# A change to a kernel

A Trainium2 kernel in Tile for eight cores. Each change is traced through the code before it is run; then its result is given, and at the end why.

## The inputs

From the reference program:

~~~python
kernel_name = 'mk_conv_seq_d2_conv_nchw256_r2_99af2b'
~~~

The reference program's inputs, by name, type and shape, before any split over the cores:

~~~text
x: bfloat16 [16, 128, 32, 32]
L0_conv_conv_w: bfloat16 [128, 128]
L0_conv_bn_gamma: bfloat16 [128]
L0_conv_bn_beta: bfloat16 [128]
L0_conv_convW_w: bfloat16 [128, 256, 3, 3]
L0_conv_convW_b: bfloat16 [128]
L0_conv_bnW_gamma: bfloat16 [128]
L0_conv_bnW_beta: bfloat16 [128]
L1_conv_W: bfloat16 [128, 128]
L1_conv_b: bfloat16 [128]
~~~

## The kernel

This version passes the check below.

~~~python
from concourse import bass, mybir
from concourse.libnrt import PhysicalAddress, logical_to_physical_core_id, get_dma_mask_from_physical
ALU = mybir.AluOpType
ACT = mybir.ActivationFunctionType
AX = mybir.AxisListType
BF = mybir.dt.bfloat16
F32 = mybir.dt.float32
POOL = mybir.EngineType.Pool
G = [list(range(8))]
NEG = -1.0e30
W36 = 36
WV = 34
KO = [4, 0, 1, 2, 3, 5, 6, 7, 8]
ROUNDS = [(0, 0, 16), (1, 0, 16), (2, 0, 16), (3, 0, 8), (3, 8, 16)]
def input_shard_spec():
    return {"x": (("core_a", "core_b", "hbm"), None, None, None)}
def _mask_count(m):
    return bin(m).count("1")
def kernel(tc, ins, outs):
    nc = tc.nc
    with tc.sbuf_pool(name="sb", bufs=1) as sb, tc.psum_pool(name="cv", bufs=1) as cvp, tc.psum_pool(name="rot", bufs=4) as rot:
        with tc.manual_schedule():
            _body(tc, nc, ins, outs[0], sb, cvp, rot)
def _body(tc, nc, ins, out, sb, cvp, rot):
    V, S, P, T = nc.vector, nc.scalar, nc.gpsimd, nc.tensor
    x = ins["x"]
    ov = out[:, :, :, :].rearrange("b c h w -> c b (h w)")
    def tl(shape, dt, name):
        return sb.tile(shape, dt, name=name)
    xin = [tl([128, 32, 32], BF, f"xin{i}") for i in range(2)]
    wxn = tl([128, 128, 9], BF, "wxn")
    wrn = tl([128, 128, 9], BF, "wrn")
    cwn = tl([128, 128], BF, "cwn")
    l1n = tl([128, 128], BF, "l1n")
    vecs = {n: tl([128, 1], BF, n) for n in ("g2", "g1", "be1", "be2", "b1")}
    b1f = tl([128, 1], F32, "b1f")
    be2f = tl([128, 1], F32, "be2f")
    ident = tl([128, 128], BF, "ident")
    diag = tl([128, 128], BF, "diag")
    sg = tl([128, 1], F32, "sg")
    g2a = tl([128, 1], F32, "g2a")
    gh = tl([128, 1], F32, "gh")
    bh = tl([128, 1], F32, "bh")
    eps1 = tl([128, 1], F32, "eps1")
    eps2 = tl([128, 1], F32, "eps2")
    dum = tl([128, 512], BF, "dum")
    dsc = tl([128, 1], F32, "dsc")
    wx = tl([128, 9, 128], BF, "wx")
    wr = tl([128, 9, 128], BF, "wr")
    cw = tl([128, 2, 128], BF, "cw")
    l1 = tl([128, 128], BF, "l1")
    lohi = tl([128, 2, 2, 512], BF, "lohi")
    junk = tl([128, 512], BF, "junk")
    junkv = tl([128, 512], BF, "junkv")
    st1 = tl([128, 2, 4], F32, "st1")
    bst = tl([128, 4, 6], F32, "bst")
    mv = tl([128, 4, 2], F32, "mv")
    sta1 = tl([128, 8, 8], F32, "sta1")
    tot1 = tl([128, 8], F32, "tot1")
    c1 = tl([128, 6, 4], F32, "c1")
    sbz = [tl([128, 4, 256], BF, f"sbz{i}") for i in range(2)]
    pq = [tl([128, 4, 256], BF, f"pq{i}") for i in range(2)]
    rt = [tl([128, 32, 32], BF, f"rt{i}") for i in range(2)]
    yp = [tl([128, 34, W36], BF, f"yp{i}") for i in range(2)]
    st2 = tl([128, 2, 5], F32, "st2")
    sta2 = tl([128, 8, 10], F32, "sta2")
    c2 = tl([128, 8], F32, "c2")
    med = [tl([128, 32, 2, 16], BF, f"med{i}") for i in range(2)]
    mr = [tl([128, r1 - r0, 32], BF, f"mr{n}") for n, (c, r0, r1) in enumerate(ROUNDS)]
    rr = [tl([128, 32 * (r1 - r0)], BF, f"rr{n}") for n, (c, r0, r1) in enumerate(ROUNDS)]
    oc = [tl([128, 32 * (r1 - r0)], BF, f"oc{n}") for n, (c, r0, r1) in enumerate(ROUNDS)]
    bigS = [tl([128, 3, 32 * (r1 - r0)], BF, f"bigS{n}") for n, (c, r0, r1) in enumerate(ROUNDS)]
    bigX = [tl([128, 4, 32 * (r1 - r0)], BF, f"bigX{n}") for n, (c, r0, r1) in enumerate(ROUNDS)]
    cv = [cvp.tile([128, 16, 32], F32, name=f"cv{c}") for c in range(4)]
    def vec(eng, key, name):
        eng.dma_start(out=vecs[key][:], in_=ins[name][:].rearrange("(p f) -> p f", f=1))
    cww = ins["L0_conv_convW_w"][:, :, :, :].rearrange("o i kh kw -> o (i kh kw)")
    xs = x[:, :, :, :].rearrange("b c h w -> b c (h w)")
    nc.sync.dma_start(out=wxn[:].rearrange("p a b -> p (a b)"), in_=cww[:, 1152:2304])
    vec(S, "g2", "L0_conv_bnW_gamma")
    nc.sync.dma_start(out=xin[0][:].rearrange("p h w -> p (h w)"), in_=xs[0])
    S.dma_start(out=cwn[:], in_=ins["L0_conv_conv_w"][:, :])
    nc.sync.dma_start(out=xin[1][:].rearrange("p h w -> p (h w)"), in_=xs[1])
    vec(S, "g1", "L0_conv_bn_gamma")
    nc.sync.dma_start(out=wrn[:].rearrange("p a b -> p (a b)"), in_=cww[:, 0:1152])
    vec(S, "be1", "L0_conv_bn_beta")
    pid = nc.sync.partition_id()
    V.memset(dsc[:], 1.0)
    V.memset(dum[:].bitcast(mybir.dt.uint32), 0)
    V.memset(eps1[:], 4.0e-5)
    V.memset(eps2[:], 1.0e-5)
    S.activation(dsc[:], dsc[:], ACT.Sqrt)
    P.memset(ident[:], 0.0)
    P.affine_select(out=ident[:], in_=ident[:], compare_op=ALU.not_equal, fill=1.0, base=0,
                    pattern=[[-1, 128]], channel_multiplier=1)
    for i in range(2):
        P.memset(yp[i][:, 0:34:33, :], NEG)
        P.memset(yp[i][:, 1:33, 16:18], NEG)
    vec(P, "be2", "L0_conv_bnW_beta")
    vec(P, "b1", "L1_conv_b")
    P.dma_start(out=l1n[:], in_=ins["L1_conv_W"][:, :])
    wps = rot.tile([128, 512], F32, name="wps", tag="rot")
    for k in range(6):
        T.matmul(wps[:], dum[:, 0:128], dum[:], start=True, stop=True)
    V.tensor_scalar(sg[:], vecs["g2"][:], 0.0, 2.0, ALU.is_ge, ALU.mult)
    V.tensor_scalar(sg[:], sg[:], -1.0, None, ALU.add)
    V.tensor_scalar(diag[:], ident[:], sg[:, 0:1], None, ALU.mult)
    def transposes(pairs):
        ps = rot.tile([128, 4, 128], F32, name="tps", tag="rot")
        for j, (s, rhs) in enumerate(pairs):
            T.matmul(ps[:, j, :], s, rhs[:], start=True, stop=True)
        return ps
    def taps(c, src, w, first, last, a=0, b=16):
        i, h = divmod(c, 2)
        for n, k in enumerate(KO):
            dh, dw = k // 3 - 1, k % 3 - 1
            r0, r1 = max(16 * h + a, -dh), min(16 * h + b, 32 - dh)
            q0, q1 = max(0, -dw), min(32, 32 - dw)
            T.matmul(cv[c][:, r0 - 16 * h:r1 - 16 * h, q0:q1], w[:, n, :],
                     src[i][:, r0 + dh:r1 + dh, q0 + dw:q1 + dw],
                     start=(first and n == 0), stop=(last and n == 8))
    ps0 = transposes([(wxn[:, :, k], diag) for k in KO[0:4]])
    ps1 = transposes([(wxn[:, :, k], diag) for k in KO[4:8]])
    ps2 = transposes([(wxn[:, :, 8], diag), (cwn[:, :], ident)])
    S.activation(wx[:, 0:4, :], ps0[:], ACT.Copy)
    V.tensor_copy(wx[:, 4:8, :], ps1[:])
    S.activation(wx[:, 8:9, :], ps2[:, 0:1, :], ACT.Copy)
    S.activation(cw[:, 0, :], ps2[:, 1, :], ACT.Copy)
    S.activation(cw[:, 1, :], ps2[:, 1, :], ACT.Copy, scale=-1.0)
    for i in range(2):
        xr = xin[i][:].rearrange("p (r two) w -> p two r w", two=2)
        for t, op in ((0, ALU.add), (1, ALU.subtract)):
            V.tensor_tensor(lohi[:, t, i, :].rearrange("p (r w) -> p r w", w=32), xr[:, 0], xr[:, 1], op)
    V.tensor_scalar(gh[:], vecs["g1"][:], 0.5, None, ALU.mult)
    V.tensor_scalar(bh[:], vecs["be1"][:], 0.5, None, ALU.mult)
    V.tensor_scalar(g2a[:], vecs["g2"][:], sg[:, 0:1], 1.0e-20, ALU.mult, ALU.max)
    taps(0, xin, wx, True, False)
    z = []
    for s in range(4):
        zb = rot.tile([128, 2, 256], F32, name="z", tag="rot")
        t, neg = divmod(s, 2)
        lv = lohi[:, t].rearrange("p i (f two) -> p two (i f)", two=2)
        zf = zb[:].rearrange("p i f -> p (i f)")
        T.matmul(zf, cw[:, 0, :], lv[:, 0], start=True, stop=False)
        T.matmul(zf, cw[:, neg, :], lv[:, 1], start=False, stop=True)
        z.append(zb)
    def zf(s):
        return z[s][:].rearrange("p i f -> p (i f)")
    S.activation(junk[:], zf(1), ACT.Copy, scale=1.0 / 512, accum_out=st1[:, 0, 1:2])
    S.activation(junk[:], zf(1), ACT.Square, scale=512.0 ** -0.5, accum_out=st1[:, 1, 1:2])
    for s in (0, 2, 3):
        V.bn_stats(bst[:, s, :], zf(s))
    for s in (0, 2, 3):
        V.bn_aggr(mv[:, s, :], bst[:, s, :])
    V.tensor_copy(st1[:, 0, 0:4:2], mv[:, 0:4:2, 0])
    V.tensor_copy(st1[:, 0, 3:4], mv[:, 3, 0:1])
    for s in (0, 2, 3):
        V.scalar_tensor_tensor(st1[:, 1, s:s + 1], mv[:, s, 0:1], mv[:, s, 0:1], mv[:, s, 1:2], ALU.mult, ALU.add)
    shared = [sta1[:], sta2[:]] + [b[:] for b in bigS] + [b[:] for b in bigX]
    with tc.collective(replica_groups=G, shared_outs=shared, sems=2 + 2 * len(ROUNDS)) as cc:
        sems = cc.sems
        inc = cc.remote_dma_broadcast_einops(sta1[:], st1[:].rearrange("p a b -> p (a b)"), remote_sem=sems[0], repeat="R p f -> S p R f")
        cc.wait_inc(sems[0], inc, acquire=[sta1[:]])
        taps(1, xin, wx, True, False)
        taps(2, xin, wx, True, False)
        taps(3, xin, wx, True, False)
        V.tensor_reduce(tot1[:], sta1[:].rearrange("p r f -> p f r"), AX.X, ALU.add)
        V.tensor_tensor(c1[:, 0, :], tot1[:, 0:4], tot1[:, 0:4], ALU.mult)
        V.tensor_scalar(c1[:, 4, :], tot1[:, 0:4], gh[:, 0:1], -0.125, ALU.mult, ALU.mult)
        V.scalar_tensor_tensor(c1[:, 1, :], tot1[:, 4:8], 8.0, c1[:, 0, :], ALU.mult, ALU.subtract)
        V.tensor_scalar(c1[:, 1, :], c1[:, 1, :], 0.0, None, ALU.max)
        S.activation(c1[:, 2, :], c1[:, 1, :], ACT.Sqrt, bias=eps1[:, 0:1], scale=1.0 / 64)
        V.reciprocal(c1[:, 2, :], c1[:, 2, :])
        V.tensor_scalar(c1[:, 3, :], c1[:, 2, :], gh[:, 0:1], None, ALU.mult)
        for s in range(4):
            V.scalar_tensor_tensor(c1[:, 5, s:s + 1], c1[:, 2, s:s + 1], c1[:, 4, s:s + 1], bh[:], ALU.mult, ALU.add)
        for i in range(2):
            for s in range(3):
                S.activation(sbz[i][:, s, :], z[s][:, i, :], ACT.Relu, bias=c1[:, 5, s:s + 1], scale=c1[:, 3, s:s + 1])
            V.tensor_scalar(sbz[i][:, 3, :], z[3][:, i, :], c1[:, 3, 3:4], c1[:, 5, 3:4], ALU.mult, ALU.add)
            V.tensor_scalar(sbz[i][:, 3, :], sbz[i][:, 3, :], 0.0, None, ALU.max)
            V.tensor_tensor(pq[i][:, 0:2, :], sbz[i][:, 0:2, :], sbz[i][:, 2:4, :], ALU.add)
            V.tensor_tensor(pq[i][:, 2:4, :], sbz[i][:, 0:2, :], sbz[i][:, 2:4, :], ALU.subtract)
            rv = rt[i][:].rearrange("p (k rp) (j cp) -> p rp k j cp", rp=2, cp=2)
            pv = pq[i][:].rearrange("p (rp t) (k j) -> p rp t k j", rp=2, j=16)
            for rp in range(2):
                V.tensor_tensor(rv[:, rp, :, :, 0], pv[:, rp, 0], pv[:, rp, 1], ALU.add)
                V.tensor_tensor(rv[:, rp, :, :, 1], pv[:, rp, 0], pv[:, rp, 1], ALU.subtract)
        ps0 = transposes([(wrn[:, :, k], diag) for k in KO[0:4]])
        ps1 = transposes([(wrn[:, :, k], diag) for k in KO[4:8]])
        ps2 = transposes([(wrn[:, :, 8], diag), (l1n[:, :], ident)])
        S.activation(wr[:, 0:4, :], ps0[:], ACT.Copy)
        S.activation(wr[:, 4:8, :], ps1[:], ACT.Copy)
        S.activation(wr[:, 8:9, :], ps2[:, 0:1, :], ACT.Copy)
        S.activation(l1[:], ps2[:, 1, :], ACT.Copy)
        V.tensor_copy(be2f[:], vecs["be2"][:])
        V.tensor_copy(b1f[:], vecs["b1"][:])
        mt = {}
        def median(i, k0, k1, sfx):
            y = yp[i]
            n = k1 - k0
            for nm, sh in (("lo", [128, n, WV]), ("hi", [128, n, WV]), ("mn", [128, n, 2, WV]), ("mx", [128, n, 2, WV]),
                           ("md", [128, n, 2, WV]), ("tt", [128, n, 2, WV]), ("tp", [128, 2 * n, 16]), ("tq", [128, 2 * n, 16]),
                           ("ml", [128, 2 * n, 16]), ("mh", [128, 2 * n, 16]), ("p", [128, 2 * n, 2, 16]), ("q", [128, 2 * n, 2, 16]),
                           ("f", [128, 2 * n, 2, 16]), ("g", [128, 2 * n, 2, 16]), ("tm", [128, 2 * n, 2, 16])):
                mt[nm] = tl(sh, BF, nm + sfx)
            m = dict(mt)
            rows = y[:, 1 + 2 * k0:1 + 2 * k1, :].rearrange("p (k t) w -> p k t w", t=2)
            u0 = y[:, 2 * k0:2 * k0 + 1, :]
            u = bass.AP(u0.tensor, u0.offset, [list(u0.ap[0]), [2 * W36, n], [3 * W36, 2], [1, WV]])
            lob = m["lo"][:].unsqueeze(2).broadcast_to([128, n, 2, WV])
            hib = m["hi"][:].unsqueeze(2).broadcast_to([128, n, 2, WV])
            def cols(t, a, b):
                return m[t][:].rearrange("p k t w -> p (k t) w")[:, :, a:b]
            def third(t):
                a = m[t][:]
                return bass.AP(a.tensor, a.offset + 17, [list(a.ap[0]), [WV, 2 * n], [-16, 2], [1, 16]])
            def bc(t):
                return m[t][:].unsqueeze(2).broadcast_to([128, 2 * n, 2, 16])
            tt = V.tensor_tensor
            MN, MX = ALU.min, ALU.max
            tt(m["lo"][:], rows[:, :, 0, 0:WV], rows[:, :, 1, 0:WV], MN); yield
            tt(m["hi"][:], rows[:, :, 0, 0:WV], rows[:, :, 1, 0:WV], MX); yield
            tt(m["mn"][:], lob, u, MN); yield
            tt(m["tt"][:], hib, u, MN); yield
            tt(m["mx"][:], hib, u, MX); yield
            tt(m["md"][:], lob, m["tt"][:], MX); yield
            tt(m["tp"][:], cols("mn", 0, 16), cols("mn", 18, 34), MX); yield
            tt(m["tq"][:], cols("mx", 0, 16), cols("mx", 18, 34), MN); yield
            tt(m["p"][:], bc("tp"), third("mn"), MX); yield
            tt(m["q"][:], bc("tq"), third("mx"), MN); yield
            tt(m["mh"][:], cols("md", 0, 16), cols("md", 18, 34), MX); yield
            tt(m["ml"][:], cols("md", 0, 16), cols("md", 18, 34), MN); yield
            tt(m["tm"][:], bc("mh"), third("md"), MN); yield
            tt(m["f"][:], m["p"][:], m["q"][:], MX); yield
            tt(m["tm"][:], bc("ml"), m["tm"][:], MX); yield
            tt(m["g"][:], m["p"][:], m["q"][:], MN); yield
            tt(m["f"][:], m["f"][:], m["tm"][:], MN); yield
            tt(med[i][:, 2 * k0:2 * k1], m["g"][:], m["f"][:], MX); yield
        def run(g, n=99):
            for _ in range(n):
                if next(g, 0) == 0:
                    return
        EV = [(0, 0, 16), (1, 0, 16), (2, 0, 16), (3, 0, 8), (3, 8, 16)]
        def evict(n):
            c, a, b = EV[n]
            i, h = divmod(c, 2)
            dst = yp[i][:, 1 + 16 * h + a:1 + 16 * h + b, :]
            ypv = dst.rearrange("p r (t j) -> p r j t", t=2)[:, :, 0:16, :]
            S.activation(ypv, cv[c][:, a:b].rearrange("p r (j t) -> p r j t", t=2), ACT.Copy, accum_out=st2[:, 0, n:n + 1])
            S.activation(junk[:, 0:32 * (b - a)], cv[c][:, a:b].rearrange("p r w -> p (r w)"), ACT.Square, scale=128.0, accum_out=st2[:, 1, n:n + 1])
        for c, a, b in EV:
            taps(c, rt, wr, False, b == 16, a, b)
        for n in range(5):
            evict(n)
        m0, m1, m2, m3, m4 = median(0, 0, 7, "a"), median(0, 7, 16, "b"), median(1, 0, 7, "c"), median(1, 7, 12, "d"), median(1, 12, 16, "e")
        run(m0)
        run(m1, 8)
        inc = cc.remote_dma_broadcast_einops(sta2[:], st2[:].rearrange("p a b -> p (a b)"), remote_sem=sems[1], repeat="R p f -> S p R f")
        cc.wait_inc(sems[1], inc, acquire=[sta2[:]])
        run(m1)
        V.tensor_reduce(c2[:, 0:2], sta2[:].rearrange("p r (t c) -> p t r c", t=2), AX.XY, ALU.add)
        V.scalar_tensor_tensor(c2[:, 2:3], c2[:, 0:1], c2[:, 0:1], c2[:, 1:2], ALU.mult, ALU.min)
        V.tensor_scalar(c2[:, 4:5], c2[:, 0:1], g2a[:, 0:1], -1.0 / 16384, ALU.mult, ALU.mult)
        V.tensor_tensor(c2[:, 3:4], c2[:, 1:2], c2[:, 2:3], ALU.subtract)
        S.activation(c2[:, 5:6], c2[:, 3:4], ACT.Sqrt, bias=eps2[:, 0:1], scale=1.0 / 16384 ** 2)
        V.reciprocal(c2[:, 5:6], c2[:, 5:6])
        V.tensor_tensor(c2[:, 6:7], c2[:, 5:6], g2a[:], ALU.mult)
        V.scalar_tensor_tensor(c2[:, 7:8], c2[:, 5:6], c2[:, 4:5], be2f[:], ALU.mult, ALU.add)
        a2, b2 = c2[:, 6:7], c2[:, 7:8]
        run(m2)
        run(m3)
        run(m4)
        def mact(n):
            c, r0, r1 = ROUNDS[n]
            i, h = divmod(c, 2)
            S.activation(mr[n][:].rearrange("p r (j t) -> p r t j", t=2), med[i][:, 16 * h + r0:16 * h + r1], ACT.Relu, bias=b2, scale=a2)
        def ract(n):
            c, r0, r1 = ROUNDS[n]
            S.activation(rr[n][:].rearrange("p (r w) -> p r w", w=32), cv[c][:, r0:r1], ACT.Relu, bias=b2, scale=a2)
        pss = {}
        def mm(n):
            sz = rr[n].shape[1]
            ps = rot.tile([128, 512], F32, name="l1ps", tag="rot")
            T.matmul(ps[:, 0:sz], ident[:], rr[n][:], start=True, stop=False)
            T.matmul(ps[:, 0:sz], l1[:], mr[n][:].rearrange("p r w -> p (r w)"), start=False, stop=True)
            pss[n] = ps[:, 0:sz]
        def ev(n):
            S.activation(oc[n][:], pss[n], ACT.Identity, bias=b1f[:, 0:1])
        def send(n):
            sS, sX = sems[2 + 2 * n], sems[3 + 2 * n]
            for arm in tc.SwitchCoreId([POOL], n=512):
                rank = arm.logical % 8
                dst = logical_to_physical_core_id(arm.logical - rank, arm.node_id_4)
                if rank == 0:
                    tot = [0, 0]
                    for r in range(1, 8):
                        p = logical_to_physical_core_id(arm.logical + r, arm.node_id_4)
                        m = get_dma_mask_from_physical(p, dst)
                        tot[r >= 4] += _mask_count(m)
                    cc.wait_inc(sS, tot[0], acquire=[bigS[n][:]])
                    cc.wait_inc(sX, tot[1], acquire=[bigX[n][:]])
                else:
                    m = get_dma_mask_from_physical(int(arm) % 128, dst)
                    pa = PhysicalAddress.from_phys(dst, node_id=arm.node_id_4)
                    o = bigS[n][:, rank - 1, :] if rank < 4 else bigX[n][:, rank - 4, :]
                    cc.remote_dma(o, oc[n][:], remote_sem=(sS if rank < 4 else sX),
                                  pid=pa.pnc, routing_id=pa.rid, dma_engine_mask=m)
        N = len(ROUNDS)
        mact(0)
        ract(0)
        mm(0)
        ract(1)
        ev(0)
        send(0)
        for n in range(1, N):
            mact(n)
            mm(n)
            if n + 1 < N:
                ract(n + 1)
            ev(n)
            send(n)
    with tc.If(pid == 0):
        for n in range(N):
            c, r0, r1 = ROUNDS[n]
            i, h = divmod(c, 2)
            fs = slice(512 * h + 32 * r0, 512 * h + 32 * r1)
            nc.sync.dma_start(out=ov[:, i, fs], in_=oc[n][:])
            nc.sync.dma_start(out=ov[:, 2 + i:8:2, fs], in_=bigS[n][:])
            nc.sync.dma_start(out=ov[:, 8 + i:16:2, fs], in_=bigX[n][:])
~~~

## The check

Each version is built for the chip and then run in the instruction-level simulator with its race detector on. The run must end, and the outputs must be finite and agree with the reference within bounds. A version can fail by a data race, a semaphore race, a deadlock, NaN or inf, wrong values, a read of memory that it has not written, or a refusal by the build. The simulator fills memory that was never written with NaN and refuses most reads of bytes that still belong to an earlier tile. Tile gives a tile its slot at its first write; tiles of one tag take their slots in the order in which the code first writes them, while other ready work may be reordered; a deadlock over slots is found when the kernel is built.

## Change 1, to the kernel above

~~~diff
--- before.py
+++ after.py
@@ -11,14 +11,16 @@
 W36 = 36
 WV = 34
 KO = [4, 0, 1, 2, 3, 5, 6, 7, 8]
-ROUNDS = [(0, 0, 16), (1, 0, 16), (2, 0, 16), (3, 0, 8), (3, 8, 16)]
+ROUNDS = [(0, 0, 6), (0, 6, 14), (1, 0, 14), (1, 14, 24), (0, 14, 32), (1, 24, 32)]
+BANKS = [(0, 0, 16), (0, 16, 32), (1, 0, 16), (1, 16, 24), (1, 24, 32)]
+I16 = mybir.dt.int16
 def input_shard_spec():
     return {"x": (("core_a", "core_b", "hbm"), None, None, None)}
 def _mask_count(m):
     return bin(m).count("1")
 def kernel(tc, ins, outs):
     nc = tc.nc
-    with tc.sbuf_pool(name="sb", bufs=1) as sb, tc.psum_pool(name="cv", bufs=1) as cvp, tc.psum_pool(name="rot", bufs=4) as rot:
+    with tc.sbuf_pool(name="sb", bufs=1) as sb, tc.psum_pool(name="cv", bufs=1) as cvp, tc.psum_pool(name="rot", bufs=3) as rot:
         with tc.manual_schedule():
             _body(tc, nc, ins, outs[0], sb, cvp, rot)
 def _body(tc, nc, ins, out, sb, cvp, rot):
@@ -61,17 +63,21 @@
     sbz = [tl([128, 4, 256], BF, f"sbz{i}") for i in range(2)]
     pq = [tl([128, 4, 256], BF, f"pq{i}") for i in range(2)]
     rt = [tl([128, 32, 32], BF, f"rt{i}") for i in range(2)]
-    yp = [tl([128, 34, W36], BF, f"yp{i}") for i in range(2)]
+    yp = tl([128, 68, W36], BF, "yp")
+    med = tl([128, 66, 2, 16], BF, "med")
+    km = tl([128, 18, WV], I16, "km")
+    kt = tl([128, 18, WV], I16, "kt")
+    kmed = tl([128, 16, 2, 16], I16, "kmed")
+    kmm = tl([128, 16, 2, 16], I16, "kmm")
     st2 = tl([128, 2, 5], F32, "st2")
     sta2 = tl([128, 8, 10], F32, "sta2")
     c2 = tl([128, 8], F32, "c2")
-    med = [tl([128, 32, 2, 16], BF, f"med{i}") for i in range(2)]
-    mr = [tl([128, r1 - r0, 32], BF, f"mr{n}") for n, (c, r0, r1) in enumerate(ROUNDS)]
-    rr = [tl([128, 32 * (r1 - r0)], BF, f"rr{n}") for n, (c, r0, r1) in enumerate(ROUNDS)]
-    oc = [tl([128, 32 * (r1 - r0)], BF, f"oc{n}") for n, (c, r0, r1) in enumerate(ROUNDS)]
-    bigS = [tl([128, 3, 32 * (r1 - r0)], BF, f"bigS{n}") for n, (c, r0, r1) in enumerate(ROUNDS)]
-    bigX = [tl([128, 4, 32 * (r1 - r0)], BF, f"bigX{n}") for n, (c, r0, r1) in enumerate(ROUNDS)]
-    cv = [cvp.tile([128, 16, 32], F32, name=f"cv{c}") for c in range(4)]
+    mr = [tl([128, r1 - r0, 32], BF, f"mr{n}") for n, (i, r0, r1) in enumerate(ROUNDS)]
+    rr = [tl([128, 32 * (r1 - r0)], BF, f"rr{n}") for n, (i, r0, r1) in enumerate(ROUNDS)]
+    oc = [tl([128, 32 * (r1 - r0)], BF, f"oc{n}") for n, (i, r0, r1) in enumerate(ROUNDS)]
+    bigS = [tl([128, 3, 32 * (r1 - r0)], BF, f"bigS{n}") for n, (i, r0, r1) in enumerate(ROUNDS)]
+    bigX = [tl([128, 4, 32 * (r1 - r0)], BF, f"bigX{n}") for n, (i, r0, r1) in enumerate(ROUNDS)]
+    cv = [cvp.tile([128, 16, 32], F32, name=f"cv{c}") for c in range(5)]
     def vec(eng, key, name):
         eng.dma_start(out=vecs[key][:], in_=ins[name][:].rearrange("(p f) -> p f", f=1))
     cww = ins["L0_conv_convW_w"][:, :, :, :].rearrange("o i kh kw -> o (i kh kw)")
@@ -81,49 +87,50 @@
     nc.sync.dma_start(out=xin[0][:].rearrange("p h w -> p (h w)"), in_=xs[0])
     S.dma_start(out=cwn[:], in_=ins["L0_conv_conv_w"][:, :])
     nc.sync.dma_start(out=xin[1][:].rearrange("p h w -> p (h w)"), in_=xs[1])
+    V.memset(dsc[:], 1.0)
+    S.activation(dsc[:], dsc[:], ACT.Sqrt)
+    nc.sync.dma_start(out=wrn[:].rearrange("p a b -> p (a b)"), in_=cww[:, 0:1152])
     vec(S, "g1", "L0_conv_bn_gamma")
-    nc.sync.dma_start(out=wrn[:].rearrange("p a b -> p (a b)"), in_=cww[:, 0:1152])
     vec(S, "be1", "L0_conv_bn_beta")
     pid = nc.sync.partition_id()
-    V.memset(dsc[:], 1.0)
     V.memset(dum[:].bitcast(mybir.dt.uint32), 0)
     V.memset(eps1[:], 4.0e-5)
     V.memset(eps2[:], 1.0e-5)
-    S.activation(dsc[:], dsc[:], ACT.Sqrt)
     P.memset(ident[:], 0.0)
     P.affine_select(out=ident[:], in_=ident[:], compare_op=ALU.not_equal, fill=1.0, base=0,
                     pattern=[[-1, 128]], channel_multiplier=1)
+    P.memset(yp[:, 0:68:67, :], NEG)
+    P.memset(yp[:, 33:35, :], NEG)
     for i in range(2):
-        P.memset(yp[i][:, 0:34:33, :], NEG)
-        P.memset(yp[i][:, 1:33, 16:18], NEG)
+        P.memset(yp[:, 34 * i + 1:34 * i + 33, 16:18], NEG)
     vec(P, "be2", "L0_conv_bnW_beta")
     vec(P, "b1", "L1_conv_b")
     P.dma_start(out=l1n[:], in_=ins["L1_conv_W"][:, :])
-    wps = rot.tile([128, 512], F32, name="wps", tag="rot")
     for k in range(6):
-        T.matmul(wps[:], dum[:, 0:128], dum[:], start=True, stop=True)
+        T.matmul(cv[0][:].rearrange("p r w -> p (r w)"), dum[:, 0:128], dum[:], start=True, stop=True)
     V.tensor_scalar(sg[:], vecs["g2"][:], 0.0, 2.0, ALU.is_ge, ALU.mult)
+    V.scalar_tensor_tensor(diag[:], ident[:], sg[:, 0:1], ident[:], ALU.mult, ALU.subtract)
     V.tensor_scalar(sg[:], sg[:], -1.0, None, ALU.add)
-    V.tensor_scalar(diag[:], ident[:], sg[:, 0:1], None, ALU.mult)
-    def transposes(pairs):
-        ps = rot.tile([128, 4, 128], F32, name="tps", tag="rot")
+    def transposes(pairs, ps=None):
+        if ps is None:
+            ps = rot.tile([128, 4, 128], F32, name="tps", tag="rot")[:]
         for j, (s, rhs) in enumerate(pairs):
             T.matmul(ps[:, j, :], s, rhs[:], start=True, stop=True)
         return ps
-    def taps(c, src, w, first, last, a=0, b=16):
-        i, h = divmod(c, 2)
+    def taps(c, src, w, first, last):
+        i, a, b = BANKS[c]
         for n, k in enumerate(KO):
             dh, dw = k // 3 - 1, k % 3 - 1
-            r0, r1 = max(16 * h + a, -dh), min(16 * h + b, 32 - dh)
+            r0, r1 = max(a, -dh), min(b, 32 - dh)
             q0, q1 = max(0, -dw), min(32, 32 - dw)
-            T.matmul(cv[c][:, r0 - 16 * h:r1 - 16 * h, q0:q1], w[:, n, :],
+            T.matmul(cv[c][:, r0 - a:r1 - a, q0:q1], w[:, n, :],
                      src[i][:, r0 + dh:r1 + dh, q0 + dw:q1 + dw],
                      start=(first and n == 0), stop=(last and n == 8))
     ps0 = transposes([(wxn[:, :, k], diag) for k in KO[0:4]])
     ps1 = transposes([(wxn[:, :, k], diag) for k in KO[4:8]])
     ps2 = transposes([(wxn[:, :, 8], diag), (cwn[:, :], ident)])
-    S.activation(wx[:, 0:4, :], ps0[:], ACT.Copy)
-    V.tensor_copy(wx[:, 4:8, :], ps1[:])
+    S.activation(wx[:, 0:4, :], ps0, ACT.Copy)
+    S.activation(wx[:, 4:8, :], ps1, ACT.Copy)
     S.activation(wx[:, 8:9, :], ps2[:, 0:1, :], ACT.Copy)
     S.activation(cw[:, 0, :], ps2[:, 1, :], ACT.Copy)
     S.activation(cw[:, 1, :], ps2[:, 1, :], ACT.Copy, scale=-1.0)
@@ -137,15 +144,18 @@
     taps(0, xin, wx, True, False)
     z = []
     for s in range(4):
-        zb = rot.tile([128, 2, 256], F32, name="z", tag="rot")
+        if s < 3:
+            zb = rot.tile([128, 2, 256], F32, name="z", tag="rot")[:]
+        else:
+            zb = cv[4][:].rearrange("p r w -> p (r w)").rearrange("p (i f) -> p i f", i=2)
         t, neg = divmod(s, 2)
         lv = lohi[:, t].rearrange("p i (f two) -> p two (i f)", two=2)
-        zf = zb[:].rearrange("p i f -> p (i f)")
+        zf = zb.rearrange("p i f -> p (i f)")
         T.matmul(zf, cw[:, 0, :], lv[:, 0], start=True, stop=False)
         T.matmul(zf, cw[:, neg, :], lv[:, 1], start=False, stop=True)
         z.append(zb)
     def zf(s):
-        return z[s][:].rearrange("p i f -> p (i f)")
+        return z[s].rearrange("p i f -> p (i f)")
     S.activation(junk[:], zf(1), ACT.Copy, scale=1.0 / 512, accum_out=st1[:, 0, 1:2])
     S.activation(junk[:], zf(1), ACT.Square, scale=512.0 ** -0.5, accum_out=st1[:, 1, 1:2])
     for s in (0, 2, 3):
@@ -161,6 +171,12 @@
         sems = cc.sems
         inc = cc.remote_dma_broadcast_einops(sta1[:], st1[:].rearrange("p a b -> p (a b)"), remote_sem=sems[0], repeat="R p f -> S p R f")
         cc.wait_inc(sems[0], inc, acquire=[sta1[:]])
+        def cvt(c):
+            return cv[c][:].rearrange("p r w -> p (r w)").rearrange("p (j o) -> p j o", j=4)
+        ps0 = transposes([(wrn[:, :, k], diag) for k in KO[0:4]], cvt(2))
+        ps1 = transposes([(wrn[:, :, k], diag) for k in KO[4:8]], cvt(3))
+        S.activation(wr[:, 0:4, :], ps0, ACT.Copy)
+        S.activation(wr[:, 4:8, :], ps1, ACT.Copy)
         taps(1, xin, wx, True, False)
         taps(2, xin, wx, True, False)
         taps(3, xin, wx, True, False)
@@ -186,28 +202,20 @@
             for rp in range(2):
                 V.tensor_tensor(rv[:, rp, :, :, 0], pv[:, rp, 0], pv[:, rp, 1], ALU.add)
                 V.tensor_tensor(rv[:, rp, :, :, 1], pv[:, rp, 0], pv[:, rp, 1], ALU.subtract)
-        ps0 = transposes([(wrn[:, :, k], diag) for k in KO[0:4]])
-        ps1 = transposes([(wrn[:, :, k], diag) for k in KO[4:8]])
         ps2 = transposes([(wrn[:, :, 8], diag), (l1n[:, :], ident)])
-        S.activation(wr[:, 0:4, :], ps0[:], ACT.Copy)
-        S.activation(wr[:, 4:8, :], ps1[:], ACT.Copy)
         S.activation(wr[:, 8:9, :], ps2[:, 0:1, :], ACT.Copy)
         S.activation(l1[:], ps2[:, 1, :], ACT.Copy)
         V.tensor_copy(be2f[:], vecs["be2"][:])
         V.tensor_copy(b1f[:], vecs["b1"][:])
-        mt = {}
-        def median(i, k0, k1, sfx):
-            y = yp[i]
-            n = k1 - k0
+        def median(E, y, ws, dt, dst, n, sfx):
+            m = {}
             for nm, sh in (("lo", [128, n, WV]), ("hi", [128, n, WV]), ("mn", [128, n, 2, WV]), ("mx", [128, n, 2, WV]),
                            ("md", [128, n, 2, WV]), ("tt", [128, n, 2, WV]), ("tp", [128, 2 * n, 16]), ("tq", [128, 2 * n, 16]),
                            ("ml", [128, 2 * n, 16]), ("mh", [128, 2 * n, 16]), ("p", [128, 2 * n, 2, 16]), ("q", [128, 2 * n, 2, 16]),
                            ("f", [128, 2 * n, 2, 16]), ("g", [128, 2 * n, 2, 16]), ("tm", [128, 2 * n, 2, 16])):
-                mt[nm] = tl(sh, BF, nm + sfx)
-            m = dict(mt)
-            rows = y[:, 1 + 2 * k0:1 + 2 * k1, :].rearrange("p (k t) w -> p k t w", t=2)
-            u0 = y[:, 2 * k0:2 * k0 + 1, :]
-            u = bass.AP(u0.tensor, u0.offset, [list(u0.ap[0]), [2 * W36, n], [3 * W36, 2], [1, WV]])
+                m[nm] = tl(sh, dt, nm + sfx)
+            rows = y[:, 1:1 + 2 * n, :].rearrange("p (k t) w -> p k t w", t=2)
+            u = bass.AP(y.tensor, y.offset, [list(y.ap[0]), [2 * ws, n], [3 * ws, 2], [1, WV]])
             lob = m["lo"][:].unsqueeze(2).broadcast_to([128, n, 2, WV])
             hib = m["hi"][:].unsqueeze(2).broadcast_to([128, n, 2, WV])
             def cols(t, a, b):
@@ -217,48 +225,60 @@
                 return bass.AP(a.tensor, a.offset + 17, [list(a.ap[0]), [WV, 2 * n], [-16, 2], [1, 16]])
             def bc(t):
                 return m[t][:].unsqueeze(2).broadcast_to([128, 2 * n, 2, 16])
-            tt = V.tensor_tensor
+            tt = E.tensor_tensor
             MN, MX = ALU.min, ALU.max
-            tt(m["lo"][:], rows[:, :, 0, 0:WV], rows[:, :, 1, 0:WV], MN); yield
-            tt(m["hi"][:], rows[:, :, 0, 0:WV], rows[:, :, 1, 0:WV], MX); yield
-            tt(m["mn"][:], lob, u, MN); yield
-            tt(m["tt"][:], hib, u, MN); yield
-            tt(m["mx"][:], hib, u, MX); yield
-            tt(m["md"][:], lob, m["tt"][:], MX); yield
-            tt(m["tp"][:], cols("mn", 0, 16), cols("mn", 18, 34), MX); yield
-            tt(m["tq"][:], cols("mx", 0, 16), cols("mx", 18, 34), MN); yield
-            tt(m["p"][:], bc("tp"), third("mn"), MX); yield
-            tt(m["q"][:], bc("tq"), third("mx"), MN); yield
-            tt(m["mh"][:], cols("md", 0, 16), cols("md", 18, 34), MX); yield
-            tt(m["ml"][:], cols("md", 0, 16), cols("md", 18, 34), MN); yield
-            tt(m["tm"][:], bc("mh"), third("md"), MN); yield
-            tt(m["f"][:], m["p"][:], m["q"][:], MX); yield
-            tt(m["tm"][:], bc("ml"), m["tm"][:], MX); yield
-            tt(m["g"][:], m["p"][:], m["q"][:], MN); yield
-            tt(m["f"][:], m["f"][:], m["tm"][:], MN); yield
-            tt(med[i][:, 2 * k0:2 * k1], m["g"][:], m["f"][:], MX); yield
+            tt(m["lo"][:], rows[:, :, 0, 0:WV], rows[:, :, 1, 0:WV], MN); yield 1
+            tt(m["hi"][:], rows[:, :, 0, 0:WV], rows[:, :, 1, 0:WV], MX); yield 1
+            tt(m["mn"][:], lob, u, MN); yield 1
+            tt(m["tt"][:], hib, u, MN); yield 1
+            tt(m["mx"][:], hib, u, MX); yield 1
+            tt(m["md"][:], lob, m["tt"][:], MX); yield 1
+            tt(m["tp"][:], cols("mn", 0, 16), cols("mn", 18, 34), MX); yield 1
+            tt(m["tq"][:], cols("mx", 0, 16), cols("mx", 18, 34), MN); yield 1
+            tt(m["p"][:], bc("tp"), third("mn"), MX); yield 1
+            tt(m["q"][:], bc("tq"), third("mx"), MN); yield 1
+            tt(m["mh"][:], cols("md", 0, 16), cols("md", 18, 34), MX); yield 1
+            tt(m["ml"][:], cols("md", 0, 16), cols("md", 18, 34), MN); yield 1
+            tt(m["tm"][:], bc("mh"), third("md"), MN); yield 1
+            tt(m["f"][:], m["p"][:], m["q"][:], MX); yield 1
+            tt(m["tm"][:], bc("ml"), m["tm"][:], MX); yield 1
+            tt(m["g"][:], m["p"][:], m["q"][:], MN); yield 1
+            tt(m["f"][:], m["f"][:], m["tm"][:], MN); yield 1
+            tt(dst, m["g"][:], m["f"][:], MX); yield 1
+        def dmed(P0, P1, sfx):
+            return median(V, yp[:, 2 * P0:2 * P1 + 2, :], W36, BF, med[:, 2 * P0:2 * P1], P1 - P0, sfx)
         def run(g, n=99):
             for _ in range(n):
                 if next(g, 0) == 0:
                     return
-        EV = [(0, 0, 16), (1, 0, 16), (2, 0, 16), (3, 0, 8), (3, 8, 16)]
         def evict(n):
-            c, a, b = EV[n]
-            i, h = divmod(c, 2)
-            dst = yp[i][:, 1 + 16 * h + a:1 + 16 * h + b, :]
+            i, a, b = BANKS[n]
+            dst = yp[:, 34 * i + 1 + a:34 * i + 1 + b, :]
             ypv = dst.rearrange("p r (t j) -> p r j t", t=2)[:, :, 0:16, :]
-            S.activation(ypv, cv[c][:, a:b].rearrange("p r (j t) -> p r j t", t=2), ACT.Copy, accum_out=st2[:, 0, n:n + 1])
-            S.activation(junk[:, 0:32 * (b - a)], cv[c][:, a:b].rearrange("p r w -> p (r w)"), ACT.Square, scale=128.0, accum_out=st2[:, 1, n:n + 1])
-        for c, a, b in EV:
-            taps(c, rt, wr, False, b == 16, a, b)
+            src = cv[n][:, 0:b - a]
+            S.activation(ypv, src.rearrange("p r (j t) -> p r j t", t=2), ACT.Copy, accum_out=st2[:, 0, n:n + 1])
+            S.activation(junk[:, 0:32 * (b - a)], src.rearrange("p r w -> p (r w)"), ACT.Square, scale=128.0, accum_out=st2[:, 1, n:n + 1])
+        for c in range(4):
+            taps(c, rt, wr, False, True)
+        taps(4, xin, wx, True, False)
+        taps(4, rt, wr, False, True)
+        wps = rot.tile([128, 512], F32, name="wps", tag="rot")
+        for k in range(20):
+            T.matmul(wps[:], dum[:, 0:128], dum[:], start=True, stop=True)
         for n in range(5):
             evict(n)
-        m0, m1, m2, m3, m4 = median(0, 0, 7, "a"), median(0, 7, 16, "b"), median(1, 0, 7, "c"), median(1, 7, 12, "d"), median(1, 12, 16, "e")
-        run(m0)
-        run(m1, 8)
+        mA, mB, mD1, mD2 = dmed(0, 7, "a"), dmed(15, 24, "b"), dmed(24, 29, "d"), dmed(29, 33, "e")
+        mC = median(P, kt[:], WV, I16, kmed[:], 8, "c")
+        ysrc = yp[:, 14:32, 0:WV].bitcast(I16)
+        run(mA, 11)
+        V.tensor_scalar(km[:], ysrc, 0, 32767, ALU.is_lt, ALU.mult)
+        run(mA)
+        P.tensor_tensor(kt[:], ysrc, km[:], ALU.bitwise_xor)
+        run(mC, 5)
         inc = cc.remote_dma_broadcast_einops(sta2[:], st2[:].rearrange("p a b -> p (a b)"), remote_sem=sems[1], repeat="R p f -> S p R f")
         cc.wait_inc(sems[1], inc, acquire=[sta2[:]])
-        run(m1)
+        run(mC, 9)
+        run(mB, 14)
         V.tensor_reduce(c2[:, 0:2], sta2[:].rearrange("p r (t c) -> p t r c", t=2), AX.XY, ALU.add)
         V.scalar_tensor_tensor(c2[:, 2:3], c2[:, 0:1], c2[:, 0:1], c2[:, 1:2], ALU.mult, ALU.min)
         V.tensor_scalar(c2[:, 4:5], c2[:, 0:1], g2a[:, 0:1], -1.0 / 16384, ALU.mult, ALU.mult)
@@ -268,25 +288,29 @@
         V.tensor_tensor(c2[:, 6:7], c2[:, 5:6], g2a[:], ALU.mult)
         V.scalar_tensor_tensor(c2[:, 7:8], c2[:, 5:6], c2[:, 4:5], be2f[:], ALU.mult, ALU.add)
         a2, b2 = c2[:, 6:7], c2[:, 7:8]
-        run(m2)
-        run(m3)
-        run(m4)
         def mact(n):
-            c, r0, r1 = ROUNDS[n]
-            i, h = divmod(c, 2)
-            S.activation(mr[n][:].rearrange("p r (j t) -> p r t j", t=2), med[i][:, 16 * h + r0:16 * h + r1], ACT.Relu, bias=b2, scale=a2)
+            i, r0, r1 = ROUNDS[n]
+            S.activation(mr[n][:].rearrange("p r (j t) -> p r t j", t=2), med[:, 34 * i + r0:34 * i + r1], ACT.Relu, bias=b2, scale=a2)
         def ract(n):
-            c, r0, r1 = ROUNDS[n]
-            S.activation(rr[n][:].rearrange("p (r w) -> p r w", w=32), cv[c][:, r0:r1], ACT.Relu, bias=b2, scale=a2)
+            i, r0, r1 = ROUNDS[n]
+            rv = rr[n][:].rearrange("p (r w) -> p r w", w=32)
+            for c, (ci, ca, cb) in enumerate(BANKS):
+                a, b = max(r0, ca), min(r1, cb)
+                if ci == i and a < b:
+                    S.activation(rv[:, a - r0:b - r0], cv[c][:, a - ca:b - ca], ACT.Relu, bias=b2, scale=a2)
         pss = {}
         def mm(n):
             sz = rr[n].shape[1]
-            ps = rot.tile([128, 512], F32, name="l1ps", tag="rot")
-            T.matmul(ps[:, 0:sz], ident[:], rr[n][:], start=True, stop=False)
-            T.matmul(ps[:, 0:sz], l1[:], mr[n][:].rearrange("p r w -> p (r w)"), start=False, stop=True)
-            pss[n] = ps[:, 0:sz]
+            pss[n] = []
+            for a in range(0, sz, 512):
+                b = min(sz, a + 512)
+                ps = rot.tile([128, 512], F32, name="l1ps", tag="rot")
+                T.matmul(ps[:, 0:b - a], ident[:], rr[n][:, a:b], start=True, stop=False)
+                T.matmul(ps[:, 0:b - a], l1[:], mr[n][:].rearrange("p r w -> p (r w)")[:, a:b], start=False, stop=True)
+                pss[n].append((ps, a, b))
         def ev(n):
-            S.activation(oc[n][:], pss[n], ACT.Identity, bias=b1f[:, 0:1])
+            for ps, a, b in pss[n]:
+                S.activation(oc[n][:, a:b], ps[:, 0:b - a], ACT.Identity, bias=b1f[:, 0:1])
         def send(n):
             sS, sX = sems[2 + 2 * n], sems[3 + 2 * n]
             for arm in tc.SwitchCoreId([POOL], n=512):
@@ -306,14 +330,31 @@
                     o = bigS[n][:, rank - 1, :] if rank < 4 else bigX[n][:, rank - 4, :]
                     cc.remote_dma(o, oc[n][:], remote_sem=(sS if rank < 4 else sX),
                                   pid=pa.pnc, routing_id=pa.rid, dma_engine_mask=m)
+        run(mB)
+        run(mD1)
         N = len(ROUNDS)
         mact(0)
         ract(0)
         mm(0)
         ract(1)
+        mact(1)
         ev(0)
         send(0)
-        for n in range(1, N):
+        mm(1)
+        ract(2)
+        ev(1)
+        send(1)
+        run(mC, 2)
+        mact(2)
+        mm(2)
+        ract(3)
+        ev(2)
+        send(2)
+        run(mC)
+        V.tensor_scalar(kmm[:], kmed[:], 0, 32767, ALU.is_lt, ALU.mult)
+        V.tensor_tensor(med[:, 14:30].bitcast(I16), kmed[:], kmm[:], ALU.bitwise_xor)
+        run(mD2)
+        for n in range(3, N):
             mact(n)
             mm(n)
             if n + 1 < N:
@@ -322,9 +363,8 @@
             send(n)
     with tc.If(pid == 0):
         for n in range(N):
-            c, r0, r1 = ROUNDS[n]
-            i, h = divmod(c, 2)
-            fs = slice(512 * h + 32 * r0, 512 * h + 32 * r1)
+            i, r0, r1 = ROUNDS[n]
+            fs = slice(32 * r0, 32 * r1)
             nc.sync.dma_start(out=ov[:, i, fs], in_=oc[n][:])
             nc.sync.dma_start(out=ov[:, 2 + i:8:2, fs], in_=bigS[n][:])
             nc.sync.dma_start(out=ov[:, 8 + i:16:2, fs], in_=bigX[n][:])
~~~

### Trace

1. Inventory, in the diff's order.
- Constants: `ROUNDS` becomes six (image, r0, r1) entries; `BANKS` describes five conv banks; `I16` is new; `rot` goes from 4 to 3 slots.
- Tiles: one `yp` [128,68,36], one `med` [128,66,2,16], new `km`, `kt`, `kmed`, `kmm` (int16), and `cv` of 5 banks.
- Preamble: the Sqrt warm-up and the `wrn` load move earlier, `yp` pads are rewritten, warm-up matmuls go to `cv[0]`, and `diag` comes from one `scalar_tensor_tensor`.
- `transposes`, `taps`: optional target AP; bounds from `BANKS`.
- z: `z[3]` lives in `cv[4]`.
- Collective: `wr` taps 0..7 are transposed through `cv[2]`, `cv[3]` earlier; `sems` is 2+12=14.
- `median`: takes engine, source, stride and dtype; `mC` runs on GpSimd over int16 keys.
- `taps(4, ...)` for xin and rt come late; 20 matmuls go to `wps`; `evict` uses `BANKS`.
- Rounds: `mact`, `ract`, `mm`, `ev`, send order and output slices.

2. PSUM space. `cv` takes 5 banks of 16*32*4 = 2048 bytes and `rot` takes 3, which is 8 of 8. It fits exactly.

3. Does three-slot rotation block? First writes on the tag run ps0, ps1, ps2, z0, z1, z2, the late ps2, wps, then l1ps. z0 needs ps0's copy to `wx`, which TensorE's own `taps(0)` needs already. z2 takes the slot of ps2, read by three ScalarE copies issued earlier. The late ps2 waits for z0's readers, the `sbz` activations. Those wait on `c1`, hence on the first collective, whose statistics come from z0..z3 already written. wps replaces z1, also read by then. Round 4 has 576 columns, so `mm(4)` takes two l1ps tiles (512 and 64) before `ev(4)`; three slots hold that. No cycle.

4. Does borrowing `cv` banks spoil accumulation? `cv[0]` receives six start matmuls, then `taps(0, xin, wx, True, False)`, whose first tap is KO[0]=4, covering the full bank with start. `cv[2]` and `cv[3]` receive four start/stop transposes each, are copied to `wr`, then `taps(2)` and `taps(3)` restart them. `cv[4]` holds z3; its last reader is VectorE's `sbz[i][:, 3, :]`, and `taps(4, xin, wx, True, False)` follows in code, so the tracked write-after-read holds it. The Trainium skill's PSUM page says a `first_mm` matmul clears bits over its whole bank and overwrites; the centre tap covers every row used (8 rows for banks 3 and 4), so no stale sum survives. The rt taps then use start=False in the same bank with no other start between. Cross-engine accesses to these banks are by tiles Tile tracks.

5. `taps` bounds. Bank 3 is (1,16,24): dh=-1 gives r0=16, r1=24, source rows 15..22, destination 0..7. Bank 4, dh=1: r1=min(32,31)=31, destination 0..6, source 25..31. Bank 0, dh=-1: r0=1, destination 1..15. All inside.

6. `diag`. At that point `sg` is 2 or 0; ident*sg - ident gives +1 or -1 on the diagonal and 0 elsewhere. `sg` is decremented afterwards for `g2a`. The values equal the old ones.

7. `yp` layout. Image i occupies rows 34i..34i+33. Pads are rows 0 and 67 (`0:68:67`), rows 33 and 34, and columns 16:18 of rows 1..32 and 35..66. `evict` writes columns 0..15 and 18..33. Columns 34 and 35 of data rows stay unwritten; do any reads reach them? The operand `rows[..., 0:WV]` and `u`'s [1, WV] stop at 33, and `ysrc` is `0:WV`. They are never read.

8. Median coverage. med row r belongs to yp row r+1. A: pairs 0..6, rows 0..13. C: source rows 14..31, 8 pairs, rows 14..29. B: pairs 15..23, rows 30..47. D1: 48..57. D2: pairs 29..32, rows 58..65, source 58..67. All 66 rows are written; rows 32 and 33 are pad results, unused. For `kt`, stride 34: the last `u` row is 2*7+3=17 of 18. `third` reaches columns 17..32 and 1..16 of WV=34. Inside.

9. Key mapping. `km` is (bits<0)*32767, either 0 or 32767, both exact in fp32. XOR with 0x7FFF for negatives gives an order-preserving int16: -0 (0x8000) becomes -1, +0 is 0. Min and max on 16-bit integers are exact in fp32 too. The inverse keeps the sign bit, so `kmm` from `kmed` is the right mask, and `med[:, 14:30].bitcast(I16)` has shape [128,16,2,16], equal to `kmed`. Values agree with a bf16 median.

10. GpSimd operands: `kt`, `ysrc`, `km` and the median scratch are all SBUF, and element i stays in its partition, so the Pool cores' lack of mutual ordering does not bite. Is `P.tensor_tensor(..., ALU.bitwise_xor)` on int16 legal there? The Trainium skill does not say anything against it; no printed line shows a rejection. This remains the open point about the build.

11. Generators. Yields are 1, so `run` continues until exhaustion. mC: 5+9+2=16, then `run(mC)` issues the last two, including the write of `kmed` before `kmm`. mA: 11 then 7. mB: 14 then 4. Scratch names have distinct suffixes a to e, so no slot sharing.

12. Round reads. `mact(0)`, `mact(1)`: rows 0..13 (A). `mact(2)`: 34..47 (B, finished before). `mact(3)`: 48..57 (D1). `mact(4)`: 14..31 (C and two rows of B). `mact(5)`: 58..65 (D2). `ract(3)` splits as bank 2 rows 14..15 and bank 3 rows 0..7; `ract(4)` as bank 0 rows 14..15 and bank 1 rows 0..15. ract indices 0..5 are each issued once before their `mm`. Row sum 6+8+14+10+18+8=64 covers both images without overlap.

13. Pool order against remote waits. On rank 0, Pool blocks in `send(0)`, `send(1)`, `send(2)` before mC's end. The peers' sends 0..2 need A, B and ScalarE work, none of it mC's tail and none of it rank 0's later work; rank 0's `st2` broadcast was issued earlier. VectorE meets `kmm` after mB and mD1, which rounds 0..2 need. ScalarE's `mact(4)` comes after `ev(3)`. No loop forms.

14. Semaphores. `sems[2+2n]`, `sems[3+2n]` for n=5 are 12 and 13 of 14, each used in one round, counted by the unchanged mask sums. Outputs use `32*r0:32*r1` of image i, matching the new rounds. `oc`, `bigS` and `bigX` total the same 64 rows; new SBUF is a few KiB, with scratch 33*1576, about 52 KB, far below the limit.

15. Weighing. No traced access lacks a writer, an order or a legal range. The riskiest new access is `z[3]` in `cv[4]`, closed by the late `taps(4, xin, wx, True, False)`; the residual doubt is the builder's view of int16 XOR on GpSimd. The forecast is a pass.

Verdict before the run: it passes the check (chance of passing: 80 in 100).

### Result

The version passed the check.

## Why change 1 passed

A near version read memory that it had not written, or went out of bounds:

~~~text
concourse.bass_interp.WorkerFailure: Worker process crashed during simulation: 1 (exit code 1), 2 (exit code 1), 3 (exit code 1), 4 (exit code 1), 5 (exit code 1), 6 (exit code 1), 8 (exit code 1)
Worker 1 raised RuntimeError: Attempt to read data for sbuf tensor kmed_151 (id: 51) accessed memory that's uninitialized
(The other workers' errors are in this exception's `raised`, and on stderr.)
~~~

From that version to this one (the hunks that bear on the fault; 10 others are left out):

~~~diff
--- before.py
+++ after.py
@@ -323,7 +333,4 @@
         run(mB)
         run(mD1)
-        V.tensor_scalar(kmm[:], kmed[:], 0, 32767, ALU.is_lt, ALU.mult)
-        V.tensor_tensor(med[:, 14:30].bitcast(I16), kmed[:], kmm[:], ALU.bitwise_xor)
-        run(mD2)
         N = len(ROUNDS)
         mact(0)
@@ -331,8 +338,22 @@
         mm(0)
         ract(1)
+        mact(1)
         ev(0)
         send(0)
+        mm(1)
+        ract(2)
+        ev(1)
+        send(1)
         run(mC, 2)
-        for n in range(1, N):
+        mact(2)
+        mm(2)
+        ract(3)
+        ev(2)
+        send(2)
+        run(mC)
+        V.tensor_scalar(kmm[:], kmed[:], 0, 32767, ALU.is_lt, ALU.mult)
+        V.tensor_tensor(med[:, 14:30].bitcast(I16), kmed[:], kmm[:], ALU.bitwise_xor)
+        run(mD2)
+        for n in range(3, N):
             mact(n)
             mm(n)
@@ -340,6 +361,4 @@
                 ract(n + 1)
             ev(n)
-            if n == 2:
-                run(mC)
             send(n)
     with tc.If(pid == 0):
~~~

The easiest break is the order of generator steps. `median` issues one instruction per `next`, and only its eighteenth, `tt(dst, m["g"][:], m["f"][:], MX)`, writes `kmed`. In this version mC gets 5 and 9 steps around the second broadcast, then `run(mC, 2)` makes 16, and `run(mC)` issues 17 and 18. Only after that come `V.tensor_scalar(kmm[:], kmed[:], ...)` and the write of `med[:, 14:30]`.

In the near version the two key-decoding lines stood right after `run(mD1)`, before `run(mC, 2)`, and `run(mC)` came inside the loop under `if n == 2:`. So `kmed` was read ahead of its only write. The message names the tensor: "sbuf tensor kmed_151" was "uninitialized". The deciding rule is the stated check: never-written memory is refused. Dependencies follow the code's order, so a read issued before any write has no writer to wait for.

The change also needs round 4, the only round that reads med rows 14 to 29, to come after the decoding. `for n in range(3, N)` starts after `run(mD2)`, so `mact(4)` follows it. Bank borrowing also holds: `taps(4, xin, wx, True, False)` restarts `cv[4]` after z3's last reader. That the pass carries over to a chip is not run.

The trace in hindsight. The forecast was right. Step 11 decided it: 5+9+2=16 of 18 steps, then `run(mC)` with "the write of `kmed` before `kmm`"; the closing step nevertheless named `z[3]` in `cv[4]` as riskiest.

Step 13 is false twice. "Pool blocks in `send(0)`, `send(1)`, `send(2)`": `cc.wait_inc` executes nothing by default and holds later accesses of `bigS` and `bigX`, not Pool in these sends. "mB and mD1, which rounds 0..2 need": of the medians, rounds 0 and 1 read only mA's rows, round 2 reads mB's, and mD1 serves round 3. Its conclusion, no loop, still holds.

The result settles step 10's doubt for this check: GpSimd's int16 `bitwise_xor` was accepted by the build.

To carry over. When a kernel issues work through generators and moves the consumer of the last step, count the steps already run at each read and confirm that the step writing the buffer is issued before it.
